# A change to a kernel

A Trainium2 kernel in raw Bass. Each change is traced through the code before it is run; then its result is given, and at the end why.

## The inputs

The reference program's inputs, by name, type and shape:

~~~text
L0_attn_x: float32 [2, 512, 512]
L0_attn_wq: float32 [512, 4096]
L0_attn_wk: float32 [512, 1024]
L0_attn_wv: float32 [512, 1024]
L0_attn_wo: float32 [4096, 512]
L0_ffn_gate_w: int32 [512, 1792]
L0_ffn_gate_z: int32 [4, 1792]
L0_ffn_gate_s: float32 [4, 1792]
L0_ffn_up_w: int32 [512, 1792]
L0_ffn_up_z: int32 [4, 1792]
L0_ffn_up_s: float32 [4, 1792]
L0_ffn_down_w: int32 [1792, 512]
L0_ffn_down_z: int32 [14, 512]
L0_ffn_down_s: float32 [14, 512]
~~~

## The kernel

This version passes the check below. Parts that the changes do not touch are left out, as marked.

~~~python
from contextlib import ExitStack
import numpy as np
import concourse.bass as bass
from concourse import mybir
F32 = mybir.dt.float32
F32R = mybir.dt.float32r
I32 = mybir.dt.int32
ALU = mybir.AluOpType
ACT = mybir.ActivationFunctionType
P = 128
BATCH, SEQ, HID = 2, 512, 512
TOK = BATCH * SEQ
KT = HID // P
TT = TOK // P
QB = SEQ // P
NKV, GQ = 8, 4
INTER = 1792
# ... lines 18 to 24 stand in the diff
        return
    eng.wait_ge(sem, count)
def three_passes(pe, out, stat, mov, first, last):
    pe.matmul(out, stat[1], mov[0], start=first, stop=False)
    pe.matmul(out, stat[0], mov[1], start=False, stop=False)
# ... lines 30 to 36 stand in the diff
        sem = lambda name: ctx.enter_context(nc.semaphore(name))
        self.ident = sb("ident_sb", [P, P])
        self.xt_hi = sb("xt_hi", [P, KT, TOK], F32R)
        self.xt_lo = sb("xt_lo", [P, KT, TOK], F32R)
        self.y = sb("y", [P, TT, HID])
        self.work = sb("work", [P, self.WORK, 512])
        self.w_hi = sb("w_hi", [P, 6, KT, P], F32R)
        self.w_lo = sb("w_lo", [P, 6, KT, P], F32R)
        self.ps = ctx.enter_context(nc.psum_tensor("ps", [P, 8, 512], F32))
# ... lines 46 to 51 left out
    def raw(self, s):
        w, z, sc = (self.work[:, 3 * s + i, :] for i in range(3))
        return w.bitcast(I32), z.bitcast(I32), sc
    def dq(self, q):
        return self.work[:, 3 * self.RING + q, :]
    def gate_up(self, pe, e, kind):
        ii, hf = ORDER[e]
        s, cols = FfnWeights.slot_of(kind, ii), slice(hf * 512, (hf + 1) * 512)
        for k in range(KT):
            last = three_passes(pe, self.ps[:, 2 * (e % 2) + kind, :], (self.w_hi[:, s, k, :], self.w_lo[:, s, k, :]),
                                (self.xt_hi[:, k, cols], self.xt_lo[:, k, cols]), k == 0, k == KT - 1)
        last.then_inc(self.gu_ready, 1)
GATE, UP, DOWN = 0, 1, 2
# ... lines 65 to 72 left out
class FfnWeights:
    def __init__(self, sh, weights):
        self.sh, self.weights = sh, weights
# ... lines 76 to 82 left out
    def piece(at):
        return FIRST[at + 2] if at < 0 else IN_BODY[at][:2]
# ... lines 85 to 87 left out
    def load(self, eng, n, at, kind, ii, pair):
        sh, s = self.sh, self.ring_slot(at)
        gate_w, gate_z, gate_s, up_w, up_z, up_s, down_w, down_z, down_s = self.weights
        to_w, to_z, to_s = sh.raw(s)
        wait(eng, sh.w_split, self.index(n, at) - sh.RING + 1)
        cols = bass.ds(pair * (2 * P) + ii * P, P)
        if kind == DOWN:
            row = bass.ds(pair * 2 + ii, 1)
            spread = lambda t: t[row, :].rearrange("a c -> (a c)").partition_broadcast(P)
            eng.dma_start(to_w, down_w[cols, :]).then_inc(sh.raw_in[s], 16)
            eng.dma_start(to_z, spread(down_z)).then_inc(sh.raw_in[s], 16)
            eng.dma_start(to_s, spread(down_s)).then_inc(sh.raw_in[s], 16)
        else:
            w, z, sc = (gate_w, gate_z, gate_s) if kind == GATE else (up_w, up_z, up_s)
            cut = lambda t: t.rearrange("p (k c) -> p k c", k=KT)
            eng.dma_start(cut(to_w), w[:, cols].rearrange("(k p) c -> p k c", p=P)).then_inc(sh.raw_in[s], 16)
            eng.dma_start(cut(to_z), z[:, cols].partition_broadcast(P)).then_inc(sh.raw_in[s], 16)
            eng.dma_start(cut(to_s), sc[:, cols].partition_broadcast(P)).then_inc(sh.raw_in[s], 16)
    def dequantise(self, dve, n, at):
        sh, s, q = self.sh, self.ring_slot(at), at % Shared.DQ
        k = self.index(n, at)
        w, z, sc = sh.raw(s)
        dve.wait_ge(sh.raw_in[s], (n * 2 + ((2 + at) // sh.RING + 1)) * 48)
        wait(dve, sh.w_split, k - sh.DQ + 1)
        dve.tensor_tensor(sh.dq(q), w, z, ALU.subtract).then_inc(sh.zero_off, 1)
        dve.wait_ge(sh.zero_off, k + 1)
        dve.tensor_tensor(sh.dq(q), sh.dq(q), sc, ALU.mult).then_inc(sh.scaled, 1)
# ... lines 115 to 117 left out
    def hi(self, act, n, at, kind, ii):
        act.wait_ge(self.sh.scaled, self.index(n, at) + 1)
        act.activation(self.target(kind, ii)[0], self.sh.dq(at % Shared.DQ), ACT.Copy).then_inc(self.sh.w_hi_done, 1)
    def lo(self, pool, n, at, kind, ii):
        hi, lo = self.target(kind, ii)
        pool.wait_ge(self.sh.w_hi_done, self.index(n, at) + 1)
        pool.tensor_tensor(lo, self.sh.dq(at % Shared.DQ), hi.bitcast(F32), ALU.subtract).then_inc(self.sh.w_split, 1)
def ffn_block(nc, sh, fw, x, out):
    gu_ready = sh.gu_ready
    with ExitStack() as ctx:
        sb = lambda name, shape, dt=F32: ctx.enter_context(nc.sbuf_tensor(name, shape, dt))
        sem = lambda name: ctx.enter_context(nc.semaphore(name))
# ... lines 130 to 135 left out
        ps = sh.ps
# ... lines 137 to 162 left out
        def _(sp):
# ... lines 164 to 169 left out
            for t in range(TT):
                sp.wait_ge(joined, t + 1)
                sp.dma_start(out[t * P:(t + 1) * P, :], res[:, t, :]).then_inc(stored, 16)
            sp.wait_ge(stored, 16 * TT)
        @block.tensor
        def _(pe):
            def gate_up(n, e):
                ii = ORDER[e][0]
                for kind in (GATE, UP):
                    wait(pe, sh.w_split, (fw.index(n, kind) if ii else fw.index(n, kind - 3)) + 1)
                    if kind == GATE:
                        wait(pe, silu_done, n * 4 + (e - 1))
                    else:
                        wait(pe, mid_done, n * 4 + (e - 1))
                    sh.gate_up(pe, e, kind)
            def down(after, t, last=False):
                pe.wait_ge(mid_split, after * 4 + (-1 if t < TT // 2 else 0))
                pe.wait_ge(sh.w_split, fw.index(after, -3 if last else -1) + 1)
                pe.wait_ge(acc_done, after * TT + (ZEROED - TT + t - 4 + 1))
# ... lines 189 to 203 left out
        def _(act):
            def silu(n, e):
                act.wait_ge(gu_ready, n * 8 + (2 * e + 1))
                wait(act, mid_done, n * 4 + (e - 1))
                act.activation(sil[:, e % 2, :], ps[:, 2 * (e % 2) + GATE, :], ACT.Silu).then_inc(silu_done, 1)
            def hi_of_mid(n, e):
                ii, hf = ORDER[e]
                act.wait_ge(mid_done, n * 4 + (e + 1))
                if e < 2 and not first(n):
                    act.wait_ge(down_ready, n * TT - (TT - 4 * (e + 1)))
                act.activation(mid_hi[:, ii, hf * 512:(hf + 1) * 512], mid[:, e % 2, :], ACT.Copy).then_inc(mid_hi_done, 1)
# ... lines 215 to 224 left out
            for t in range(TT):
                act.wait_ge(acc_done, ZEROED + TT * (PAIRS - 1) + t + 1)
                act.activation(acc[:, t, :], acc[:, t, :], ACT.Silu).then_inc(gate_done, 1)
        @block.gpsimd
        def _(pool):
            def split_mid(n, e):
                ii, hf = ORDER[e]
                pool.wait_ge(mid_hi_done, n * 4 + (e + 1))
                cols = slice(hf * 512, (hf + 1) * 512)
                pool.tensor_tensor(mid_lo[:, ii, cols], mid[:, e % 2, :], mid_hi[:, ii, cols].bitcast(F32),
                                   ALU.subtract).then_inc(mid_split, 1)
# ... lines 236 to 240 left out
            for t in range(0, TT, TT // ZEROED):
                pool.memset(acc[:, t:t + TT // ZEROED, :], 0.0).then_inc(acc_done, 1)
            over_pairs(pool, body)
            for t in range(TT - 1):
                pool.wait_ge(gate_done, t + 1)
                pool.tensor_tensor(acc[:, t, :], acc[:, t, :], sh.y[:, t, :], ALU.mult).then_inc(gated, 1)
        @block.vector
        def _(dve):
            def middle(n, e):
                dve.wait_ge(gu_ready, n * 8 + (2 * e + 2))
                dve.wait_ge(silu_done, n * 4 + (e + 1))
                wait(dve, mid_split, n * 4 + (e - 1))
                dve.tensor_tensor(mid[:, e % 2, :], sil[:, e % 2, :], ps[:, 2 * (e % 2) + UP, :], ALU.mult).then_inc(mid_done, 1)
            def accumulate(after, t):
                dve.wait_ge(down_ready, after * TT + (t + 1 - TT))
                dve.tensor_tensor(acc[:, t, :], ps_down[:, t % 4, :], acc[:, t, :], ALU.add).then_inc(acc_done, 1)
            def join(t):
                if t == 0:
                    dve.wait_ge(res_in, 16)
                if t == TT - 1:
                    dve.wait_ge(gate_done, TT)
                    dve.tensor_tensor(acc[:, t, :], acc[:, t, :], sh.y[:, t, :], ALU.mult).then_inc(last_gated, 1)
# ... lines 263 to 265 left out
                dve.tensor_tensor(res[:, t, :], acc[:, t, :], res[:, t, :], ALU.add).then_inc(joined, 1)
            def body(n, last):
                for e in range(4):
                    for at, _kind, _ii, _ahead in pieces(n, last, e):
                        fw.dequantise(dve, n, at)
# ... lines 271 to 276 left out
            for t in range(TT):
                accumulate(PAIRS, t)
                if t >= 2:
# ... lines 280 to 328 stand in the diff
        ident_ld = sem("ident_ld")
        stat_done = sem("stat_done")
        var_done = sem("var_done")
        root_done = sem("root_done")
        newton = sem("newton")
        xn_done = sem("xn_done")
        turned = sem("turned")
        xt_hi_done = sem("xt_hi_done")
# ... lines 337 to 361 stand in the diff
        o_hi_done = sem("o_hi_done")
        o_split = sem("o_split")
        y_ready = sem("y_ready")
        y_added = sem("y_added")
        block = ctx.enter_context(nc.Block())
        def over_heads(eng, body):
            body(0, False)
# ... lines 369 to 374 stand in the diff
            if p >= WO_:
                src = wo[bass.ds(g * (GQ * P) + (p - WO_) * P, P), :]
                dst = raw[s][:, :]
            else:
                w, col = (wk, g * P) if p == K_ else (wv, g * P) if p == V_ else (wq, g * (GQ * P) + (p - Q_) * P)
                src = w[:, bass.ds(col, P)].rearrange("(k p) c -> p k c", p=P)
                dst = raw[s][:, :].rearrange("p (k c) -> p k c", k=KT)
            eng.dma_start(dst, src).then_inc(raw_in[s], 16)
        def split_target(g, p):
# ... lines 384 to 386 left out
            half = (g & 1) * (GQ * HID)
            at = bass.ds(half + (p - WO_) * HID, HID)
            return wo_hi[:, at], wo_lo[:, at]
        def weight_hi(act, g, p):
            act.wait_ge(raw_in[p % RING], g * 32 + (p // RING + 1) * 16)
            act.activation(split_target(g, p)[0], raw[p % RING][:, :], ACT.Copy).then_inc(w_hi_done, 1)
        def weight_lo(pool, g, p):
# ... lines 394 to 402 stand in the diff
            def load_x(tiles):
                for t in tiles:
                    sp.dma_start(xin[:, t, :], x[t * P:(t + 1) * P, :]).then_inc(x_in[t], 16)
            load_x(range(0, GROUP, 2))
            for p in range(2):
                load_weight(sp, 0, p)
# ... lines 409 to 415 stand in the diff
                if not last:
                    for p in range(NPIECE):
                        load_weight(sp, g + 1, p)
# ... lines 419 to 434 stand in the diff
                                        (xt_hi[:, t, cols], xt_lo[:, t, cols]), t == 0, t == KT - 1)
                last.then_inc(proj_ready, 1)
            def turn_v(unit, b):
                pe.wait_ge(proj_drained, unit * PROJ + TURN)
                for t in range(QB):
# ... lines 440 to 468 stand in the diff
                    if isinstance(g, int) and g == 0:
                        return
                    owner = g + 1
                else:
                    owner = g
                    wait(pe, w_split, g * NPIECE + NPIECE)
                n = g * 8 + (4 * b + j)
                pe.wait_ge(o_split, n)
                wait(pe, y_added, n - 1)
                par = (j - 1) % 2
                for h in range(GQ):
                    last = three_passes(pe, ps_y[:, :], (o_hi[:, par, h, :], o_lo[:, par, h, :]),
                                        split_target(owner, WO_ + h), h == 0, h == GQ - 1)
                last.then_inc(y_ready, 1)
            def turn_x(group):
                for t in range(group * GROUP, (group + 1) * GROUP):
                    pe.wait_ge(xn_done, t + 1)
                    for k in range(KT):
# ... lines 487 to 495 stand in the diff
            pe.wait_ge(xt_done, GROUP)
            for k in range(TURN):
# ... lines 498 to 507 stand in the diff
                for b in range(2):
# ... lines 509 to 568 stand in the diff
            def root_of_var(group):
                cols = slice(group * GROUP, (group + 1) * GROUP)
                act.wait_ge(var_done, TT // 2 * (group + 1) + group + 1)
                act.activation(root[:, cols], var[:, cols], ACT.Sqrt).then_inc(root_done, 1)
            def hi_of_x(group):
                for t in range(group * GROUP, (group + 1) * GROUP):
                    act.wait_ge(turned, t + 1)
                    act.activation(xt_hi[:, :, t * P:(t + 1) * P],
                                   ps[:, t, :].rearrange("p (k c) -> p k c", k=KT), ACT.Copy).then_inc(xt_hi_done, 1)
            for t in range(1, TT, 2):
                act.dma_start(xin[:, t, :], x[t * P:(t + 1) * P, :]).then_inc(x_in[t], 16)
                if t == GROUP - 1:
                    act.dma_start(ident[:, :], ident_in).then_inc(ident_ld, 16)
            root_of_var(0)
            for p in range(2):
                weight_hi(act, 0, p)
# ... lines 585 to 645 stand in the diff
                                    wait(act, y_ready, g * 8)
                                weight_hi(act, g + 1, p)
            over_heads(act, body)
# ... lines 649 to 711 stand in the diff
                    dve.bn_stats(stats[:, t, :], xin[:, t, :]).then_inc(stat_done, 1)
                for t in tiles:
                    dve.wait_ge(stat_done, t + 1)
                    dve.bn_aggr(mv[:, t, :], stats[:, t, :]).then_inc(var_done, 1)
            def variance(group):
                c = slice(group * GROUP, (group + 1) * GROUP)
                dve.wait_ge(var_done, GROUP * (group + 1) + group)
                dve.tensor_scalar(var[:, c], mv[:, c, 1], EPS, None, ALU.add).then_inc(var_done, 1)
            def normed(group):
                c = slice(group * GROUP, (group + 1) * GROUP)
# ... lines 722 to 725 left out
                dve.tensor_tensor(r2[:, c], r0[:, c], r0[:, c], ALU.mult).then_inc(newton, 1)
                dve.wait_ge(newton, done + 2)
                dve.tensor_tensor(corr[:, c], r2[:, c], var[:, c], ALU.mult).then_inc(newton, 1)
                dve.wait_ge(newton, done + 3)
                dve.tensor_scalar(r2[:, c], corr[:, c], -0.5, 1.5, ALU.mult, ALU.add).then_inc(newton, 1)
                dve.wait_ge(newton, done + 4)
                dve.tensor_tensor(rstd[:, c], r0[:, c], r2[:, c], ALU.mult).then_inc(newton, 1)
                dve.wait_ge(newton, done + 5)
                for t in range(group * GROUP, (group + 1) * GROUP):
                    dve.tensor_scalar(xin[:, t, :], xin[:, t, :], mv[:, t, 0:1], rstd[:, t:t + 1],
                                      ALU.subtract, ALU.mult).then_inc(xn_done, 1)
            def lo_of_x(group):
                for t in range(group * GROUP, (group + 1) * GROUP):
                    dve.wait_ge(xt_hi_done, t + 1)
                    dve.tensor_tensor(xt_lo[:, :, t * P:(t + 1) * P], ps[:, t, :].rearrange("p (k c) -> p k c", k=KT),
                                      xt_hi[:, :, t * P:(t + 1) * P].bitcast(F32), ALU.subtract).then_inc(xt_done, 1)
            def drain_v(unit, b):
                dve.wait_ge(proj_ready, unit * PROJ + (V_ + 1))
                dve.tensor_copy(v_t[:, :], bank(b, V_)).then_inc(proj_drained, 1)
            def lo_of_v(unit, b):
# ... lines 746 to 776 stand in the diff
                                  o_hi[:, j % 2, :, :].bitcast(F32), ALU.subtract).then_inc(o_split, 1)
            def add_y(g, b, j):
                if isinstance(g, int) and (g, b, j) == (0, 0, 0):
                    return
                tile = (4 * b + j - 1) % TT
                if isinstance(g, int) and (g, b, j) == (0, 0, 1):
                    dve.wait_ge(y_zeroed, 1)
                dve.wait_ge(y_ready, g * 8 + (4 * b + j))
                if isinstance(g, int) and g == 0 and tile < TT - 1:
# ... lines 786 to 855 stand in the diff
    with ExitStack() as ctx:
        sh = Shared(nc, ctx)
# ... lines 858 to 877 stand in the diff
    from concourse.bass_utils import run_bass_kernel_spmd
    nc = bacc.Bacc("TRN2", target_bir_lowering=False, num_devices=1)
    arrays = {name: np.ascontiguousarray(a) for name, a in inputs.items()}
    arrays.update(shape_constants())
    aps = {name: nc.dram_tensor(name, a.shape, mybir.dt.from_np(a.dtype), kind="ExternalInput").ap()
           for name, a in arrays.items()}
    out = nc.dram_tensor("out", (BATCH, SEQ, HID), F32, kind="ExternalOutput").ap()
# ... lines 885 to 887 left out
~~~

## The check

Each version is built for the chip and then run in the instruction-level simulator with its race detector on. The run must end, and the outputs must be finite and agree with the reference within bounds. A version can fail by a data race, a semaphore race, a deadlock, NaN or inf, wrong values, a read of memory that it has not written, or a refusal by the build. The simulator fills memory that was never written with NaN and refuses most reads of bytes that still belong to an earlier tile.

## Change 1, to the kernel above

~~~diff
--- before.py
+++ after.py
@@ -18,7 +18,6 @@
 NI = INTER // P
 PAIRS = NI // 2
 EPS = 1e-5
-SM_SCALE = float(P) ** -0.5
 MASKED = -3.0e38
 def wait(eng, sem, count):
     if isinstance(count, int) and count <= 0:
@@ -30,7 +29,7 @@
     return pe.matmul(out, stat[0], mov[0], start=False, stop=last)
 class Shared:
     WORK = 11
-    ROPE_AT = 5
+    ROPE_AT = 9
     RING, DQ = 3, 2
     def __init__(self, nc, ctx):
         sb = lambda name, shape, dt=F32: ctx.enter_context(nc.sbuf_tensor(name, shape, dt))
@@ -280,49 +279,51 @@
                     join(t - 2)
             for t in range(TT - 2, TT):
                 join(t)
-def attention_block(nc, sh, fw, x, wq, wk, wv, wo, cos_in, sin_in, mask_in, ident_in):
+def attention_block(nc, sh, fw, x, wq, wk, wv, wo, cos_in, sin_in, causal_in, keep_in, ident_in):
     K_, Q_, V_, WO_ = 0, 1, 5, 6
     NPIECE = 10
     RING = 5
     UNITS = NKV * BATCH
     ident, xt_hi, xt_lo, y, w_hi, w_lo = sh.ident, sh.xt_hi, sh.xt_lo, sh.y, sh.w_hi, sh.w_lo
     raw = [sh.work[:, s, :] for s in range(RING)]
-    swap, direct, roped = (sh.work[:, Shared.ROPE_AT + 2 * i:Shared.ROPE_AT + 2 * i + 2, :] for i in range(3))
+    roped = sh.work[:, Shared.ROPE_AT:Shared.ROPE_AT + 2, :]
     xin = y
     PROJ = 7
     TURN = 6
     with ExitStack() as ctx:
         sb = lambda name, shape, dt=F32: ctx.enter_context(nc.sbuf_tensor(name, shape, dt))
         sem = lambda name: ctx.enter_context(nc.semaphore(name))
-        cos = sb("cos", [P, SEQ])
-        sin = sb("sin", [P, SEQ])
-        mask = sb("mask_sb", [P, 2 * P])
-        wo_hi = sb("wo_hi", [P, 2 * GQ * HID], F32R)
-        wo_lo = sb("wo_lo", [P, 2 * GQ * HID], F32R)
         q_hi = sb("q_hi", [P, 2, GQ, SEQ], F32R)
         q_lo = sb("q_lo", [P, 2, GQ, SEQ], F32R)
-        k_hi = sb("k_hi", [P, 2, P + SEQ], F32R)
-        k_lo = sb("k_lo", [P, 2, P + SEQ], F32R)
         v_t = sb("v_t", [P, SEQ])
         v_hi = sb("v_hi", [P, 2, QB, P], F32R)
         v_lo = sb("v_lo", [P, 2, QB, P], F32R)
-        probs = sb("probs", [P, GQ, 2 * P])
+        probs = sb("probs", [P, GQ, P])
+        o_hi = sb("o_hi", [P, 2, GQ, P], F32R)
+        o_lo = sb("o_lo", [P, 2, GQ, P], F32R)
+        k_hi = sb("k_hi", [P, 2, SEQ], F32R)
+        k_lo = sb("k_lo", [P, 2, SEQ], F32R)
+        pt_hi = sb("pt_hi", [P, 2, GQ * P], F32R)
+        pt_lo = sb("pt_lo", [P, 2, GQ * P], F32R)
+        wo_hi = sb("wo_hi", [P, 2 * GQ * HID], F32R)
+        wo_lo = sb("wo_lo", [P, 2 * GQ * HID], F32R)
+        cos = sb("cos", [P, SEQ])
+        sin = sb("sin", [P, SEQ])
+        kept = sb("kept", [P, 2, GQ * P])
+        causal = sb("causal_sb", [P, P])
+        keep = sb("keep_sb", [P, 2, P])
         neg_max = sb("neg_max", [P, GQ])
         total = sb("total", [P, GQ])
-        waited = sb("waited", [P, 2])
+        waited = sb("waited", [P, 1])
         preload = sb("preload", [P, 2])
         inv = sb("inv", [P, GQ])
-        pt_hi = sb("pt_hi", [P, 2, GQ * P], F32R)
-        pt_lo = sb("pt_lo", [P, 2, GQ * P], F32R)
-        o_hi = sb("o_hi", [P, 2, GQ, P], F32R)
-        o_lo = sb("o_lo", [P, 2, GQ, P], F32R)
         stats = sb("stats", [P, TT, 6])
         mv = sb("mv", [P, TT, 2])
         var, root, r0, r2, corr, rstd = (sb(name, [P, TT]) for name in ("var", "root", "r0", "r2", "corr", "rstd"))
         ps = sh.ps
-        ps_proj = ps[:, 0:2, :]
-        ps_score = ps[:, 2:4, :].rearrange("p a (h c) -> p (a h) c", h=2)
-        ps_pt = ps[:, 4:6, :]
+        ps_proj = ps[:, 0:3, :]
+        ps_pt = ps[:, 3, :]
+        ps_score = ps[:, 4:6, :].rearrange("p a (h w c) -> p (a h) w c", h=2, w=2)
         ps_o = ps[:, 6, :]
         ps_y = ps[:, 7, :]
         x_in = [sem(f"x_in{t}") for t in range(TT)]
@@ -337,25 +338,24 @@
         xt_done = sem("xt_done")
         y_zeroed = sem("y_zeroed")
         table_in = sem("table_in")
-        pad_done = sem("pad_done")
         raw_in = [sem(f"att_raw_in{s}") for s in range(RING)]
         w_hi_done = sem("w_hi_done")
         w_split = sem("w_split")
         proj_ready = sem("proj_ready")
         proj_drained = sem("proj_drained")
         v_hi_done = sem("v_hi_done")
-        swapped = sem("swapped")
-        sin_part = sem("sin_part")
-        rope_sum = sem("rope_sum")
+        sin_done = sem("sin_done")
+        cos_done = sem("cos_done")
         rope_hi = sem("rope_hi")
         rope_split = sem("rope_split")
         scores_ready = sem("scores_ready")
-        shifted = sem("shifted")
-        bank_seen = sem("bank_seen")
+        folded = sem("folded")
+        max_done = sem("max_done")
         exp_done = sem("exp_done")
         inv_done = sem("inv_done")
         probs_ready = sem("probs_ready")
         pt_ready = sem("pt_ready")
+        kept_done = sem("kept_done")
         pt_hi_done = sem("pt_hi_done")
         pt_split = sem("pt_split")
         o_ready = sem("o_ready")
@@ -369,6 +369,10 @@
             with eng.Fori(1, NKV - 1) as g:
                 body(g, False)
             body(NKV - 1, True)
+        def windows(j):
+            return range(0 if j else 1, 2)
+        def parts(unit, j):
+            return unit * (2 * QB - 1) + (2 * j - 1 if j else 0)
         def load_weight(eng, g, p):
             s = p % RING
             wait(eng, w_split, g * NPIECE + (p - RING + 1))
@@ -394,9 +398,13 @@
             pool.wait_ge(w_hi_done, g * NPIECE + (p + 1))
             hi, lo = split_target(g, p)
             pool.tensor_tensor(lo, raw[p % RING][:, :], hi.bitcast(F32), ALU.subtract).then_inc(w_split, 1)
-        SPLIT_AT = {(0, 1): (0, 1), (0, 2): (2, 3), (0, 3): (4, 5), (1, 0): (6,), (1, 1): (7,), (1, 2): (8,), (1, 3): (9,)}
-        FFN_AT = ((-2,), (-1,), (0,), (1,))
-        bank = lambda b, k: ps_proj[:, (PROJ * b + k) % 2, :]
+        SPLIT_AT = {(0, 0): (0,), (0, 1): (1,), (0, 2): (2,), (0, 3): (3, 4), (1, 0): (5,), (1, 1): (6,),
+                    (1, 2): (7, 8), (1, 3): (9,)}
+        FFN_AT = {(0, 3): (-2,), (1, 0): (-1,), (1, 1): (0,), (1, 2): (1,)}
+        BEFORE, AFTER = (1, 3, 5), (2, 4, None)
+        BANK = ((0, 1, 2, 0, 1, 2, 0), (1, 2, 0, 1, 2, 0, 1))
+        FREE = ((-1, 0, -2), (-2, -1, 0))
+        bank = lambda b, k: ps_proj[:, BANK[b][k], :]
         GROUP = TT // 2
         @block.sync
         def _(sp):
@@ -409,7 +417,8 @@
             load_x(range(GROUP, TT, 2))
             sp.dma_start(cos[:, :], cos_in).then_inc(table_in, 16)
             sp.dma_start(sin[:, :], sin_in).then_inc(table_in, 16)
-            sp.dma_start(mask[:, :], mask_in).then_inc(table_in, 16)
+            sp.dma_start(causal[:, :], causal_in).then_inc(table_in, 16)
+            sp.dma_start(keep[:, :, :], keep_in).then_inc(table_in, 16)
             for p in range(2, NPIECE):
                 load_weight(sp, 0, p)
             def body(g, last):
@@ -419,16 +428,12 @@
             over_heads(sp, body)
             sp.wait_ge(w_split, NKV * NPIECE)
             for at in range(-2, EARLY):
-                if at == -1:
-                    sp.wait_ge(rope_split, UNITS * 5)
                 fw.load(sp, 0, at, *fw.piece(at), 0)
         @block.tensor
         def _(pe):
             def project(g, unit, b, k):
-                if k == TURN:
-                    return turn_v(unit, b)
                 wait(pe, w_split, g * NPIECE + (k + 1))
-                wait(pe, proj_drained, unit * PROJ + (k - 1))
+                wait(pe, proj_drained, unit * PROJ + (k - 2 if k >= 3 else FREE[b][k]))
                 for t in range(KT):
                     cols = slice(b * SEQ, (b + 1) * SEQ)
                     last = three_passes(pe, bank(b, k), (w_hi[:, k, t, :], w_lo[:, k, t, :]),
@@ -440,29 +445,27 @@
                     last = pe.transpose(bank(b, TURN)[:, t * P:(t + 1) * P], v_t[:, t * P:(t + 1) * P], ident[:, :])
                 last.then_inc(proj_ready, 1)
             def scores(n, unit, b, j, heads=range(GQ)):
-                wait(pe, shifted, n * GQ)
+                wait(pe, exp_done, n * GQ)
+                w0 = windows(j)[0]
                 for h in heads:
                     wait(pe, rope_split, unit * 5 + (h + 2))
                     q = [t[:, b, h, j * P:(j + 1) * P] for t in (q_hi, q_lo)]
-                    k = [t[:, b, j * P:(j + 2) * P] for t in (k_hi, k_lo)]
-                    last = three_passes(pe, ps_score[:, h, :], q, k, True, True)
-                    if h % 2:
+                    k = [t[:, b, (j - 1 + w0) * P:(j + 1) * P] for t in (k_hi, k_lo)]
+                    last = three_passes(pe, ps_score[:, h, w0:2, :].rearrange("p w c -> p (w c)"), q, k, True, True)
+                    if h == GQ - 1:
                         last.then_inc(scores_ready, 1)
-            def turn_probs(n, j):
-                wait(pe, pt_split, n)
+            def turn_probs(n):
                 for h in range(GQ):
                     pe.wait_ge(probs_ready, n * GQ + (h + 1))
-                    for w in range(0 if j else 1, 2):
-                        last = pe.transpose(ps_pt[:, w, h * P:(h + 1) * P], probs[:, h, w * P:(w + 1) * P], ident[:, :])
+                    last = pe.transpose(ps_pt[:, h * P:(h + 1) * P], probs[:, h, :], ident[:, :])
                 last.then_inc(pt_ready, 1)
             def weigh_values(n, unit, b, j):
-                pe.wait_ge(pt_split, n + 1)
                 pe.wait_ge(proj_drained, unit * PROJ + PROJ)
                 wait(pe, o_split, n)
-                windows = range(0 if j else 1, 2)
-                for w in windows:
+                for i, w in enumerate(windows(j)):
+                    pe.wait_ge(pt_split, parts(unit, j) + (i + 1))
                     v = [t[:, b, j - 1 + w, :] for t in (v_hi, v_lo)]
-                    last = three_passes(pe, ps_o[:, :], v, (pt_hi[:, w, :], pt_lo[:, w, :]), w == windows[0], w == 1)
+                    last = three_passes(pe, ps_o[:, :], v, (pt_hi[:, w, :], pt_lo[:, w, :]), i == 0, w == 1)
                 last.then_inc(o_ready, 1)
             def project_out(g, b, j):
                 if (b, j) == (0, 0):
@@ -487,9 +490,11 @@
                         last = pe.transpose(ps[:, t, k * P:(k + 1) * P], xin[:, t, k * P:(k + 1) * P], ident[:, :])
                     last.then_inc(turned, 1)
             def ffn_product(e, kind):
-                if e == 1:
-                    pe.wait_ge(shifted, UNITS * QB * GQ)
+                if (e, kind) == (1, UP):
+                    pe.wait_ge(kept_done, UNITS * (2 * QB - 1))
                 pe.wait_ge(sh.w_split, kind + 1)
+                if (e, kind) == (0, GATE):
+                    pe.wait_ge(proj_drained, UNITS * PROJ)
                 sh.gate_up(pe, e, kind)
             pe.wait_ge(ident_ld, 16)
             turn_x(0)
@@ -498,10 +503,9 @@
                 if k == 3:
                     turn_x(1)
                 project(0, 0, 0, k)
-            pe.wait_ge(pad_done, 2)
+            pe.wait_ge(xt_done, TT)
             scores(0, 0, 0, 0, range(0, 2))
-            project(0, 0, 0, TURN)
-            pe.wait_ge(xt_done, TT)
+            turn_v(0, 0)
             project(0, 1, 1, 0)
             scores(0, 0, 0, 0, range(2, GQ))
             def body(g, last):
@@ -509,60 +513,53 @@
                     unit = g * 2 + b
                     ahead = not (last and b == 1)
                     gn, un, bn = (g, g * 2 + 1, 1) if b == 0 else (g + 1, g * 2 + 2, 0)
-                    def ahead_project(*ks):
-                        if ahead:
-                            for k in ks:
-                                project(gn, un, bn, k)
                     for j in range(QB):
                         n = g * 8 + (4 * b + j)
-                        if j == 0 and not (isinstance(g, int) and (g, b) == (0, 0)):
-                            ahead_project(0)
-                        turn_probs(n, j)
+                        turn_probs(n)
+                        if ahead and j == QB - 1:
+                            turn_v(un, bn)
                         if j < QB - 1:
-                            scores(g * 8 + (4 * b + j + 1), unit, b, j + 1)
-                        ahead_project(*((1,), (2,), (4, 5), (6,))[j])
-                        if not ahead and j == 3:
-                            ffn_product(1, GATE)
+                            scores(n + 1, unit, b, j + 1)
+                        elif ahead:
+                            scores(n + 1, un, bn, 0)
+                        if ahead and j < QB - 1:
+                            project(gn, un, bn, BEFORE[j])
+                        elif not last:
+                            project(g + 1, unit + 2, b, 0)
+                        elif not ahead and j < QB - 1:
+                            ffn_product(*((0, GATE), (0, UP), (1, GATE))[j])
                         project_out(g, b, j)
-                        if j == QB - 1 and ahead:
-                            scores(g * 8 + (4 * b + j + 1), un, bn, 0)
+                        if not ahead and j == QB - 1:
+                            ffn_product(1, UP)
                         weigh_values(n, unit, b, j)
-                        if j == 1:
-                            ahead_project(3)
-                        if not ahead and j == 1:
-                            ffn_product(0, GATE)
-                        if not ahead and j >= 2:
-                            ffn_product(j - 2, UP)
+                        if ahead and j < QB - 1 and AFTER[j]:
+                            project(gn, un, bn, AFTER[j])
             over_heads(pe, body)
             project_out(NKV - 1, 1, QB)
         @block.scalar
         def _(act):
-            def swap_halves(unit, b, i):
-                par = (5 * b + i) % 2
-                act.wait_ge(proj_ready, unit * PROJ + (i + 1))
-                wait(act, rope_sum, unit * 5 + (i - 1))
-                src = bank(b, i)
-                act.activation(swap[0:P // 2, par, :], src[P // 2:P, :], ACT.Copy)
-                act.activation(swap[P // 2:P, par, :], src[0:P // 2, :], ACT.Copy).then_inc(swapped, 1)
             def rope_target(b, i):
-                return (k_hi[:, b, P:P + SEQ], k_lo[:, b, P:P + SEQ]) if i == 0 else (q_hi[:, b, i - 1, :], q_lo[:, b, i - 1, :])
+                return (k_hi[:, b, :], k_lo[:, b, :]) if i == 0 else (q_hi[:, b, i - 1, :], q_lo[:, b, i - 1, :])
             def hi_of_roped(unit, b, i):
-                act.wait_ge(rope_sum, unit * 5 + (i + 1))
+                act.wait_ge(proj_drained, unit * PROJ + (i + 1))
                 act.activation(rope_target(b, i)[0], roped[:, (5 * b + i) % 2, :], ACT.Copy).then_inc(rope_hi, 1)
             def hi_of_v(unit, b):
                 act.wait_ge(proj_ready, unit * PROJ + PROJ)
                 act.activation(v_hi[:, b, :, :], bank(b, TURN).rearrange("p (t c) -> p t c", t=QB),
                                ACT.Copy).then_inc(v_hi_done, 1)
-            def exps(n, j):
-                cols = slice(0 if j else P, 2 * P)
+            def exps(n):
+                act.wait_ge(max_done, n + 1)
                 for h in range(GQ):
-                    act.wait_ge(shifted, n * GQ + (h + 1))
-                    act.activation(probs[:, h, cols], probs[:, h, cols], ACT.Exp, scale=-1.0, bias=neg_max[:, h:h + 1],
+                    act.activation(probs[:, h, :], ps_score[:, h, 1, :], ACT.Exp, bias=neg_max[:, h:h + 1],
                                    accum_out=total[:, h:h + 1]).then_inc(exp_done, 1)
-            def hi_of_probs(n, j):
-                act.wait_ge(pt_ready, n + 1)
-                w = slice(0 if j else 1, 2)
-                act.activation(pt_hi[:, w, :], ps_pt[:, w, :], ACT.Copy).then_inc(pt_hi_done, 1)
+            def normalise(n):
+                act.wait_ge(inv_done, n + 1)
+                for h in range(GQ):
+                    act.activation(probs[:, h, :], probs[:, h, :], ACT.Copy, scale=inv[:, h:h + 1]).then_inc(probs_ready, 1)
+            def hi_of_probs(unit, j):
+                for i, w in enumerate(windows(j)):
+                    act.wait_ge(kept_done, parts(unit, j) + (i + 1))
+                    act.activation(pt_hi[:, w, :], kept[:, w, :], ACT.Copy).then_inc(pt_hi_done, 1)
             def hi_of_o(n, j):
                 act.wait_ge(o_ready, n + 1)
                 act.activation(o_hi[:, j % 2, :, :], ps_o.rearrange("p (h c) -> p h c", h=GQ), ACT.Copy).then_inc(o_hi_done, 1)
@@ -585,61 +582,50 @@
             hi_of_x(0)
             for p in range(2, 6):
                 weight_hi(act, 0, p)
-            swap_halves(0, 0, 0)
             root_of_var(1)
             act.wait_ge(root_done, 2)
             act.activation(preload[:, 0:1], root[:, 0:1], ACT.Exp)
-            swap_halves(0, 0, 1)
             hi_of_roped(0, 0, 0)
-            swap_halves(0, 0, 2)
             hi_of_roped(0, 0, 1)
             hi_of_x(1)
             hi_of_roped(0, 0, 2)
-            swap_halves(0, 0, 3)
             hi_of_roped(0, 0, 3)
-            swap_halves(0, 0, 4)
             for p in range(6, 8):
                 weight_hi(act, 0, p)
             hi_of_roped(0, 0, 4)
-            exps(0, 0)
+            hi_of_v(0, 0)
             for p in range(8, 10):
                 weight_hi(act, 0, p)
-            hi_of_v(0, 0)
+            exps(0)
+            hi_of_roped(1, 1, 0)
+            normalise(0)
             def body(g, last):
                 for b in range(2):
                     ahead = not (last and b == 1)
+                    unit = g * 2 + b
                     un, bn = (g * 2 + 1, 1) if b == 0 else (g * 2 + 2, 0)
                     for j in range(QB):
                         n = g * 8 + (4 * b + j)
-                        if ahead and j == 0:
-                            swap_halves(un, bn, 0)
-                        hi_of_probs(n, j)
-                        if ahead and j == 2:
-                            hi_of_roped(un, bn, 3)
-                        if ahead and j == 3:
+                        more = ahead or j < QB - 1
+                        hi_of_probs(unit, j)
+                        if more:
+                            exps(n + 1)
+                        if ahead and 0 < j < QB - 1:
+                            hi_of_roped(un, bn, AFTER[j - 1])
+                        if ahead and j == QB - 1:
                             hi_of_v(un, bn)
-                        if j < QB - 1:
-                            exps(g * 8 + (4 * b + j + 1), j + 1)
-                        elif ahead:
-                            exps(g * 8 + (4 * b + j + 1), 0)
-                        if ahead and j == 0:
-                            hi_of_roped(un, bn, 0)
-                            swap_halves(un, bn, 1)
-                        if ahead and j == 1:
-                            swap_halves(un, bn, 2)
-                        if ahead and j == 2:
-                            swap_halves(un, bn, 4)
-                        if not ahead:
-                            act.wait_ge(proj_ready, UNITS * PROJ)
-                            for at in FFN_AT[j]:
+                        if more:
+                            normalise(n + 1)
+                        if ahead and j < 2:
+                            hi_of_roped(un, bn, BEFORE[j])
+                        if not last and j == QB - 1:
+                            hi_of_roped(unit + 2, b, 0)
+                        if last:
+                            for at in FFN_AT.get((b, j), ()):
                                 fw.hi(act, 0, at, *fw.piece(at))
                         hi_of_o(n, j)
-                        if ahead and j < 3:
-                            hi_of_roped(un, bn, (1, 2, 4)[j])
-                        if ahead and j == 1:
-                            swap_halves(un, bn, 3)
                         if not last:
-                            for p in SPLIT_AT.get((b, j), ()):
+                            for p in SPLIT_AT[b, j]:
                                 if p < WO_:
                                     act.wait_ge(proj_ready, (g * 2 + 1) * PROJ + (p + 1))
                                 else:
@@ -649,63 +635,46 @@
             act.activation(preload[:, 1:2], root[:, 0:1], ACT.Silu)
         @block.gpsimd
         def _(pool):
-            def times_sin(unit, b, i):
-                par = (5 * b + i) % 2
-                pool.wait_ge(swapped, unit * 5 + (i + 1))
-                wait(pool, rope_split, unit * 5 + (i - 1))
-                pool.tensor_tensor(roped[:, par, :], swap[:, par, :], sin[:, :], ALU.mult).then_inc(sin_part, 1)
-            def rotate(unit, b, i):
-                par = (5 * b + i) % 2
-                times_sin(unit, b, i)
-                pool.wait_ge(sin_part, unit * 5 + (i + 1))
-                pool.wait_ge(proj_drained, unit * PROJ + (i + 1))
-                pool.tensor_tensor(roped[:, par, :], roped[:, par, :], direct[:, par, :], ALU.add).then_inc(rope_sum, 1)
             def lo_of_roped(unit, b, i):
                 pool.wait_ge(rope_hi, unit * 5 + (i + 1))
-                hi, lo = (k_hi[:, b, P:P + SEQ], k_lo[:, b, P:P + SEQ]) if i == 0 else (q_hi[:, b, i - 1, :], q_lo[:, b, i - 1, :])
+                hi, lo = (k_hi[:, b, :], k_lo[:, b, :]) if i == 0 else (q_hi[:, b, i - 1, :], q_lo[:, b, i - 1, :])
                 pool.tensor_tensor(lo, roped[:, (5 * b + i) % 2, :], hi.bitcast(F32), ALU.subtract).then_inc(rope_split, 1)
-            for p in range(2):
-                weight_lo(pool, 0, p)
-            pool.wait_ge(table_in, 48)
-            for p in range(2, 6):
+            def lo_of_probs(unit, j):
+                for i, w in enumerate(windows(j)):
+                    pool.wait_ge(pt_hi_done, parts(unit, j) + (i + 1))
+                    pool.tensor_tensor(pt_lo[:, w, :], kept[:, w, :], pt_hi[:, w, :].bitcast(F32),
+                                       ALU.subtract).then_inc(pt_split, 1)
+            for p in range(6):
                 weight_lo(pool, 0, p)
             for i in range(5):
-                times_sin(0, 0, i)
-                if i > 0:
-                    lo_of_roped(0, 0, i - 1)
-            lo_of_roped(0, 0, 4)
+                lo_of_roped(0, 0, i)
             for p in range(WO_, NPIECE):
                 weight_lo(pool, 0, p)
+            lo_of_roped(1, 1, 0)
             pool.wait_ge(turned, TT)
             pool.memset(y[:, TT - 1, :], 0.0).then_inc(y_zeroed, 1)
             def body(g, last):
                 for b in range(2):
                     ahead = not (last and b == 1)
+                    unit = g * 2 + b
                     un, bn = (g * 2 + 1, 1) if b == 0 else (g * 2 + 2, 0)
                     for j in range(QB):
-                        if ahead and j == 0:
-                            rotate(un, bn, 0)
-                            lo_of_roped(un, bn, 0)
+                        lo_of_probs(unit, j)
+                        if ahead and 0 < j < QB - 1:
+                            lo_of_roped(un, bn, AFTER[j - 1])
                         if ahead and j < 2:
-                            rotate(un, bn, j + 1)
-                            lo_of_roped(un, bn, j + 1)
-                        if ahead and j == 1:
-                            rotate(un, bn, 3)
-                        if ahead and j == 2:
-                            lo_of_roped(un, bn, 3)
-                            rotate(un, bn, 4)
-                            lo_of_roped(un, bn, 4)
+                            lo_of_roped(un, bn, BEFORE[j])
+                        if not last and j == QB - 1:
+                            lo_of_roped(unit + 2, b, 0)
+                        if last:
+                            for at in FFN_AT.get((b, j), ()):
+                                fw.lo(pool, 0, at, *fw.piece(at))
                         if not last:
-                            for p in SPLIT_AT.get((b, j), ()):
+                            for p in SPLIT_AT[b, j]:
                                 weight_lo(pool, g + 1, p)
-                        if not ahead:
-                            for at in FFN_AT[j]:
-                                fw.lo(pool, 0, at, *fw.piece(at))
             over_heads(pool, body)
         @block.vector
         def _(dve):
-            for t in (k_hi, k_lo):
-                dve.memset(t[:, :, 0:P].bitcast(F32), 0.0).then_inc(pad_done, 1)
             def statistics(tiles):
                 for t in tiles:
                     dve.wait_ge(x_in[t], 16)
@@ -746,31 +715,36 @@
                 dve.wait_ge(v_hi_done, unit + 1)
                 dve.tensor_tensor(v_lo[:, b, :, :], bank(b, TURN).rearrange("p (t c) -> p t c", t=QB),
                                   v_hi[:, b, :, :].bitcast(F32), ALU.subtract).then_inc(proj_drained, 1)
-            def cos_part(unit, b, i):
-                dve.wait_ge(swapped, unit * 5 + (i + 1))
-                wait(dve, rope_sum, unit * 5 + (i - 1))
-                dve.tensor_tensor(direct[:, (5 * b + i) % 2, :], bank(b, i), cos[:, :],
-                                  ALU.mult).then_inc(proj_drained, 1)
-            def mask_and_max(n, j):
-                cols = slice(0 if j else P, 2 * P)
-                for h in range(GQ):
-                    if h % 2 == 0:
-                        dve.wait_ge(scores_ready, n * 2 + (h // 2 + 1))
-                        dve.memset(waited[:, h // 2:h // 2 + 1], 0.0).then_inc(bank_seen, 1)
-                    dve.tensor_tensor_reduce(probs[:, h, cols], ps_score[:, h, cols], mask[:, cols], -SM_SCALE, 3.0e38,
-                                             ALU.add, ALU.min, neg_max[:, h:h + 1]).then_inc(shifted, 1)
-            def normalise(n, j):
-                cols = slice(0 if j else P, 2 * P)
+            def rope(unit, b, i):
+                par, half, at = (5 * b + i) % 2, P // 2, bank(b, i)
+                dve.wait_ge(proj_ready, unit * PROJ + (i + 1))
+                wait(dve, rope_split, unit * 5 + (i - 1))
+                dve.tensor_tensor(roped[0:half, par, :], at[half:P, :], sin[half:P, :], ALU.mult)
+                dve.tensor_tensor(roped[half:P, par, :], at[0:half, :], sin[0:half, :], ALU.mult).then_inc(sin_done, 1)
+                dve.tensor_tensor(at, at, cos[:, :], ALU.mult).then_inc(cos_done, 1)
+                dve.wait_ge(sin_done, unit * 5 + (i + 1))
+                dve.wait_ge(cos_done, unit * 5 + (i + 1))
+                dve.tensor_tensor(roped[:, par, :], at, roped[:, par, :], ALU.add).then_inc(proj_drained, 1)
+            def fold_and_max(n, j):
+                dve.wait_ge(scores_ready, n + 1)
+                dve.memset(waited[:, :], 0.0)
+                own = ps_score[:, :, 1, :]
+                over_h = lambda m: m.unsqueeze(1).broadcast_to([P, GQ, P])
+                if j:
+                    dve.copy_predicated(own, over_h(causal[:, :]).bitcast(I32), ps_score[:, :, 0, :]).then_inc(folded, 1)
+                else:
+                    dve.tensor_tensor(own, own, over_h(causal[:, :]), ALU.add).then_inc(folded, 1)
+                dve.wait_ge(folded, n + 1)
+                dve.tensor_reduce(neg_max[:, :], own, mybir.AxisListType.X, ALU.max, negate=True).then_inc(max_done, 1)
+            def invert(n):
                 dve.wait_ge(exp_done, n * GQ + GQ)
                 dve.reciprocal(inv[:, :], total[:, :]).then_inc(inv_done, 1)
-                dve.wait_ge(inv_done, n + 1)
-                for h in range(GQ):
-                    dve.tensor_scalar(probs[:, h, cols], probs[:, h, cols], inv[:, h:h + 1], None,
-                                      ALU.mult).then_inc(probs_ready, 1)
-            def lo_of_probs(n, j):
-                dve.wait_ge(pt_hi_done, n + 1)
-                w = slice(0 if j else 1, 2)
-                dve.tensor_tensor(pt_lo[:, w, :], ps_pt[:, w, :], pt_hi[:, w, :].bitcast(F32), ALU.subtract).then_inc(pt_split, 1)
+            def unfold(n, unit, j):
+                dve.wait_ge(pt_ready, n + 1)
+                for w in windows(j):
+                    dve.tensor_tensor(kept[:, w, :].rearrange("p (h c) -> p h c", h=GQ),
+                                      ps_pt.rearrange("p (h c) -> p h c", h=GQ),
+                                      keep[:, w, :].unsqueeze(1).broadcast_to([P, GQ, P]), ALU.mult).then_inc(kept_done, 1)
             def lo_of_o(n, j):
                 dve.wait_ge(o_hi_done, n + 1)
                 dve.tensor_tensor(o_lo[:, j % 2, :, :], ps_o.rearrange("p (h c) -> p h c", h=GQ),
@@ -786,70 +760,54 @@
                     dve.tensor_copy(y[:, tile, :], ps_y).then_inc(y_added, 1)
                 else:
                     dve.tensor_tensor(y[:, tile, :], ps_y, y[:, tile, :], ALU.add).then_inc(y_added, 1)
-            def sum_rotation(i):
-                dve.wait_ge(sin_part, i + 1)
-                dve.wait_ge(proj_drained, i + 1)
-                dve.tensor_tensor(roped[:, i % 2, :], roped[:, i % 2, :], direct[:, i % 2, :], ALU.add).then_inc(rope_sum, 1)
             statistics(range(0, GROUP))
             variance(0)
             normed(0)
             lo_of_x(0)
             statistics(range(GROUP, TT))
             variance(1)
-            dve.wait_ge(table_in, 48)
-            cos_part(0, 0, 0)
-            sum_rotation(0)
+            dve.wait_ge(table_in, 64)
             normed(1)
-            cos_part(0, 0, 1)
-            sum_rotation(1)
-            cos_part(0, 0, 2)
-            sum_rotation(2)
+            rope(0, 0, 0)
+            rope(0, 0, 1)
             lo_of_x(1)
-            cos_part(0, 0, 3)
-            sum_rotation(3)
-            cos_part(0, 0, 4)
+            rope(0, 0, 2)
+            rope(0, 0, 3)
+            rope(0, 0, 4)
             drain_v(0, 0)
-            sum_rotation(4)
-            mask_and_max(0, 0)
-            normalise(0, 0)
             lo_of_v(0, 0)
+            rope(1, 1, 0)
+            fold_and_max(0, 0)
+            invert(0)
             def body(g, last):
                 for b in range(2):
                     ahead = not (last and b == 1)
+                    unit = g * 2 + b
                     un, bn = (g * 2 + 1, 1) if b == 0 else (g * 2 + 2, 0)
                     for j in range(QB):
                         n = g * 8 + (4 * b + j)
-                        nxt = g * 8 + (4 * b + j + 1)
-                        if ahead and j == 0:
-                            cos_part(un, bn, 0)
-                        lo_of_probs(n, j)
-                        if not ahead and j == QB - 1:
-                            for at in FFN_AT[j]:
-                                fw.dequantise(dve, 0, at)
-                        if ahead and j == 3:
+                        more = ahead or j < QB - 1
+                        unfold(n, unit, j)
+                        if more:
+                            fold_and_max(n + 1, (j + 1) % QB)
+                        if ahead and 0 < j < QB - 1:
+                            rope(un, bn, AFTER[j - 1])
+                        if ahead and j == QB - 1:
                             lo_of_v(un, bn)
-                        if j == QB - 1:
-                            add_y(g, b, j)
-                        if j < QB - 1:
-                            mask_and_max(nxt, j + 1)
-                        elif ahead:
-                            mask_and_max(nxt, 0)
-                        if not ahead and j < QB - 1:
-                            for at in FFN_AT[j]:
-                                fw.dequantise(dve, 0, at)
-                        if j < QB - 1:
-                            normalise(nxt, j + 1)
-                        elif ahead:
-                            normalise(nxt, 0)
-                        if ahead and j < QB - 1:
-                            cos_part(un, bn, (1, 2, 4)[j])
+                        if more:
+                            invert(n + 1)
+                        if ahead and j < 2:
+                            rope(un, bn, BEFORE[j])
                         if ahead and j == 2:
                             drain_v(un, bn)
-                        if j < QB - 1:
-                            add_y(g, b, j)
+                        if not last and j == QB - 1:
+                            rope(unit + 2, b, 0)
+                        if last:
+                            for at in FFN_AT.get((b, j), ()):
+                                dve.wait_ge(rope_split, UNITS * 5)
+                                fw.dequantise(dve, 0, at)
+                        add_y(g, b, j)
                         lo_of_o(n, j)
-                        if ahead and j == 1:
-                            cos_part(un, bn, 3)
             over_heads(dve, body)
             add_y(NKV - 1, 1, QB)
 def build(nc, a, out):
@@ -858,20 +816,22 @@
         x = a["L0_attn_x"].rearrange("b s h -> (b s) h")
         fw = FfnWeights(sh, [a[f"L0_ffn_{m}_{v}"] for m in ("gate", "up", "down") for v in "wzs"])
         attention_block(nc, sh, fw, x, a["L0_attn_wq"], a["L0_attn_wk"], a["L0_attn_wv"], a["L0_attn_wo"],
-                        a["rope_cos"], a["rope_sin"], a["mask"], a["ident"])
+                        a["rope_cos"], a["rope_sin"], a["causal"], a["keep"], a["ident"])
         ffn_block(nc, sh, fw, x, out.rearrange("b s h -> (b s) h"))
 def shape_constants():
     half = P // 2
     inv_freq = (np.float32(10000.0) ** (-np.arange(half, dtype=np.float32) / np.float32(half))).astype(np.float32)
     angle = inv_freq[:, None] * np.arange(SEQ, dtype=np.float32)[None, :]
-    cos, sin = np.cos(angle), np.sin(angle)
-    q, c = np.arange(P)[:, None], np.arange(2 * P)[None, :]
-    mask = np.where((c > q) & (c <= q + P), np.float32(0.0), np.float32(MASKED))
+    scale = float(P) ** -0.25
+    cos, sin = np.cos(angle) * np.float32(scale), np.sin(angle) * np.float32(scale)
+    q, c = np.arange(P)[:, None], np.arange(P)[None, :]
+    own = q <= c
     return {
         "ident": np.eye(P, dtype=np.float32),
         "rope_cos": np.concatenate([cos, cos]),
-        "rope_sin": np.concatenate([-sin, sin]),
-        "mask": mask.astype(np.float32),
+        "rope_sin": np.concatenate([sin, -sin]),
+        "causal": np.where(c > q, np.float32(MASKED), np.float32(0.0)).astype(np.float32),
+        "keep": np.stack([~own, own], axis=1).astype(np.float32),
     }
 def kernel(**inputs):
     import concourse.bacc as bacc
~~~

### Trace

1. Hunks in order.
- `SM_SCALE` goes. `ROPE_AT` becomes 9.
- The swap and direct buffers go. `kept`, `causal`, `keep` arrive, `probs` and `k_hi/k_lo` shrink, and allocations are reordered.
- PSUM: proj banks 0-2, pt bank 3, score banks 4-5, o 6, y 7.
- Semaphores: `sin_done`, `cos_done`, `folded`, `max_done`, `kept_done` replace six others.
- `windows`, `parts`, `BANK`, `FREE`, `SPLIT_AT`, `FFN_AT` set new schedules.
- SP: a fourth table DMA; the rope wait before FFN loads goes.
- PE: projections run three banks deep, with new score, transpose and FFN placement.
- ACT: exp straight from PSUM, then normalise.
- Pool: low parts remain.
- DVE: rope, fold, invert, unfold.
- Constants: scaled cos/sin, negated sine half moved, `causal`, `keep`.

2. Space, bytes per partition. Shared: 512 + 32768 + 16384 + 22528 + 24576 = 96768. Attention: q 32768, v_t 2048, v 8192, probs 2048, o 8192, k 8192, pt 8192, wo 32768, cos/sin 4096, kept 4096, causal 512, keep 1024, small 508 = 112636. The total is 209404 against about 208 KiB; padding of about fifteen small tensors does not use the remaining bytes, about 3400.

3. Values. `roped[0:half]` takes `at[half:P] * sin[half:P]`, and that half now holds -sin; the other half takes +sin. This is the old rotation. Scale P^-0.25 on both q and k gives P^-0.5. Old mask: window 0 open for c > q, window 1 for c <= q. `copy_predicated` puts window 0 where `causal` is nonzero (c > q), so each column has exactly one source. After the transpose the partition is the key; `own` is key <= query, goes to keep[:,1], and its complement to keep[:,0]. For j = 0 the add of -3e38 leaves exp at 0, and only window 1 is used. The values hold.

4. Operand legality. Rope's sin products have one PSUM and one SBUF input, both starting at 64 or both at 0. Fold with j > 0 reads an SBUF mask and one PSUM tensor; unfold reads PSUM and SBUF. The Trainium skill limits VectorE to one PSUM tensor input, and each obeys it. The PSUM writes are fp32. Signatures for `copy_predicated` and `negate=True` cannot be checked from the printed lines.

5. Does the in-place `at * cos` clobber the sin reads? It follows them on the same strict-FIFO engine. The Trainium skill's VectorE page says a next op does not start until the pipe empties, and its warning concerns read-after-write. The actual RAW, the final add, waits on both `sin_done` and `cos_done`. The first sin product has no increment of its own, but the second, later in the same queue, has one. Closed.

6. Projection banks. Within a unit, k >= 3 reuses the bank of k-3 and waits for k-2 drains: exact. Entering b=1: k=0 uses bank 1, last used by k=4 (five drains, -2); k=1 uses bank 2, last k=5 (-1); k=2 uses bank 0, last TURN (0). `FREE[1]` is (-2,-1,0). Entering b=0: bank 0 last k=5 (-1), bank 1 last TURN (0), bank 2 last k=4 (-2). `FREE[0]` is (-1,0,-2). `turn_v` waits six drains, more than the four its bank needs. Drain order on DVE is 0..4, V, lo_of_v, next unit's 0, which matches the counts.

7. Prologue, possible cycle? PE does k=0..2, `turn_x(1)`, k=3..5. DVE `normed(1)` needs `root_of_var(1)`, which ACT reaches before any roped wait. DVE ropes 0 and 1, then `lo_of_x(1)` needs ACT `hi_of_x(1)`, behind hi_of_roped 0 and 1: available. Rope 2 needs rope_split 1, and Pool has pieces 0-5 first, all fed by ACT. `turn_v(0,0)` needs six drains with no need of scores. `project(0,1,1,0)` needs 5. DVE rope(1,1,0) needs proj_ready 8 and rope_split 4. Fold(0) needs score heads 2,3, hence rope_split 5. Exp, invert and normalise follow. Scores in banks 4-5 come after `pe.wait_ge(xt_done, TT)`, so the x transposes there are drained. No cycle. `table_in` 64 is four DMAs, all awaited by DVE before rope.

8. Group 0, unit 0. n=0: PE turn_probs(0), scores(1) at exp_done 4, project k=1 at drained 6, weigh at pt_split 1, k=2 at 7. DVE unfold, fold(1), invert(1), rope 1 matches ACT hi_of_probs, exps(1), normalise(1), roped 1. n=1: k=3 at 8, k=4 at 9; DVE rope 2, invert, rope 3 needs rope_split 7 = 5+2, supplied by Pool's items 0 and 1. n=2: k=5 at 10, rope 4, drain_v. n=3: turn_v at 13, scores(4) at rope_split 10, then project(1,2,0,0) at drained 13 and w_split 11; piece 0 was split at (0,0). DVE fold(4) precedes lo_of_v, and ACT exps(4) precedes hi_of_v: same order, no crossing.

9. Weights. Piece p<6 waits proj_ready (2g+1)*7+p+1, so both batches are done with the slot. Pieces 1, 2, 3/4 and 5 are split at (0,1), (0,2), (0,3), (1,0), ahead of their use in b=1 steps 0,0,1,2. WO pieces need y_ready 8g, which project_out(g,0,0) supplies. Closed.

10. Early write of `k_hi[:, b]` for unit+2 at j=3: does PE still read it? Its projection is issued after scores of j=3, which PE issued at j=2. PE matmuls complete in order per the Trainium skill's TensorE page, so proj_ready implies those reads ended. `roped` alternates slots across units (5b+i parity), and rope waits for the second-previous split.

11. `kept`, `pt_hi`, bank 3. Unfold(n) waits pt_ready n+1; PE reaches turn_probs(n) only after weigh_values(n-1) waited pt_split, so Pool's reads of `kept` and DVE's reads of bank 3 are over. ACT's read precedes normalise(n). `parts` gives 0,1,3,5 and 7 per unit. Closed.

12. Score bank and statistics. scores(n) waits exp_done 4n, after fold and exp of n-1; the split-head start increments once, at head 3. Exps(n+1) rewrites `probs` after kept_done of n, and `total` after inv_done. Invert(n+1) rewrites `inv` after an exp queued behind normalise(n). Each three-pass group finishes before another start clears its bank's bits.

13. FFN handover. Dequantise uses work 9 and 10, now `roped`. DVE waits rope_split 80; item 80 is Pool's at last (0,2), before (0,3). The raw slots are 0-8, and slots 5-8 have no attention user, so the dropped SP wait loses nothing. The removed proj_ready 112 wait on ACT: at last (0,3) `hi_of_v(15)` waits exactly 15*7+7 = 112 before fw.hi writes w_hi, and Pool follows. Products 0/GATE, 0/UP, 1/GATE go to banks 0-2 behind proj_drained 112. 1/UP goes to bank 3 behind kept_done 112, whose last transpose is already issued. The gu_ready order is unchanged.

14. Reordered allocations matter only if the FFN block could start before attention ends; the block's setup lines are left out and show nothing.

15. No fault stands. The riskiest new access is fw.hi overwriting `w_hi` at last (0,3), closed by `act.wait_ge(proj_ready, unit * PROJ + PROJ)`; next is the in-place PSUM rope. Residual doubt lies in builder acceptance of the new calls. The forecast is a pass.

Verdict before the run: it passes the check (chance of passing: 80 in 100).

### Result

The version failed with a data race.

~~~text
RaceCondition: Single-core race (core 0)
WRITE(ps) without proper synchronization with prior op READ(ps) which is DVE instruction #41, but this WRITE is only synchronized with DVE instructions through #36.
Prior Instruction I-3394 : DVE TensorTensor wait:S[proj_ready]>=1 out=[dt.float32@work_set+4608:[[5632, 64], [1, 512]]] in=[dt.float32@ps_set+262144:[[4096, 64], [1, 512]], dt.float32@sin_set+32768:[[512, 64], [1, 512]]] op=AluOpType.mult 
Current Instruction I-3396 : DVE TensorTensor out=[dt.float32@ps_set:[[4096, 128], [1, 512]]] in=[dt.float32@ps_set:[[4096, 128], [1, 512]], dt.float32@cos_set:[[512, 128], [1, 512]]] op=AluOpType.mult  update:S[cos_done]++1
~~~

## Trying a fix

The message pairs two VectorE instructions of the first `rope(0, 0, 0)`. I-3394, DVE #41, reads the upper half of PSUM bank 0: +262144 is 64 rows of 4096, and +4608 in `work` is slot 9. It is the first sine product. I-3396 is the change's in-place `dve.tensor_tensor(at, at, cos[:, :], ALU.mult)`, which overwrites all 128 partitions of that bank, while its known completions reach only #36. `sin_done` is awaited after it, too late for the write. Step 5 relied on queue order for this write-after-read. The second sine product has the same exposure on the lower half. The repair must order the write behind both reads. Moving the existing wait does that, since `sin_done` comes from the later of the two. `fold_and_max` already waits on `folded` before its dependent reduction.

~~~diff
--- before.py
+++ after.py
@@ -722,6 +722,6 @@
                 dve.tensor_tensor(roped[0:half, par, :], at[half:P, :], sin[half:P, :], ALU.mult)
                 dve.tensor_tensor(roped[half:P, par, :], at[0:half, :], sin[0:half, :], ALU.mult).then_inc(sin_done, 1)
+                dve.wait_ge(sin_done, unit * 5 + (i + 1))
                 dve.tensor_tensor(at, at, cos[:, :], ALU.mult).then_inc(cos_done, 1)
-                dve.wait_ge(sin_done, unit * 5 + (i + 1))
                 dve.wait_ge(cos_done, unit * 5 + (i + 1))
                 dve.tensor_tensor(roped[:, par, :], at, roped[:, par, :], ALU.add).then_inc(proj_drained, 1)
~~~

Before the in-place write, `sin_done` now reaches `unit * 5 + (i + 1)`, once both products of that call have finished. The final add still waits on `cos_done` and comes after the moved wait. No count, space or engine order changes, and the products precede the wait on the same engine, so no cycle appears. The remaining risk is a later fault that this early race hid, in the new fold, unfold or FFN handover; their printed waits recount correctly. Chance of passing: 84 in 100.

The patched version passed the check.

The pass confirms that waiting on `sin_done` before the in-place product clears the race, and that no later fault was hidden; it was not run on a chip. The single increment on the second product sufficed. The patch cures the fault with a real ordering. It keeps the rest of the change. No other printed place showed the slip.

## Why change 1 failed

The deciding rule comes from the message: on VectorE, a write over bytes that an earlier VectorE instruction reads must be ordered behind it by a wait or an explicit drain, and queue order is not counted. Before the change, `cos_part` read the bank and wrote `direct`, so nothing on VectorE overwrote it.

For the reported pair only the checker objects, by the VectorE page's model of held instructions: the second product's PSUM input starts in quadrant 0 after one in quadrant 2, so it starts only once the first has finished. The in-place write is not held by that model, since its inputs start in quadrant 0 like those of the second product, and no earlier output into PSUM starts elsewhere. That the second product's read is likely safe from it too is therefore only an inference.

The trace in hindsight. The forecast of a pass was wrong. Step 5 asked the right question, about exactly this pair, and closed it with "It follows them on the same strict-FIFO engine". It took the page's read-after-write warning as the limit of what needs a wait, and left out that page's remark that an instruction which is not held starts earlier. The printed code showed the wait on `sin_done` only below the overwrite. Step 15 ranked the in-place PSUM product second among the risks but kept the pass. The patched version moves that one wait and needs no further increment: the later product's completion covers the earlier one. The space sum of step 2 and the bank and `FREE` counts of step 6 recount correctly.

To carry over. When a change turns an out-of-place operation into one that overwrites its input, look for a semaphore wait, direct or through other waits, or an explicit drain, between every other earlier reader of those bytes and the overwrite, VectorE readers before a VectorE write included. Where it is a wait, check that each compute reader is covered by the awaited count, by its own increment or by that of a later compute instruction on its engine.
